# A change to a kernel

A Trainium2 kernel in Tile for eight cores. Each change is traced through the code before it is run; then its result is given, and at the end why.

## The inputs

From the reference program:

~~~python
kernel_name = 'mk_adaln_attn_ffn_d1_seqx_r8_8c3dda'
~~~

The reference program's inputs, by name, type and shape, before any split over the cores:

~~~text
x: bfloat16 [8, 256, 128]
cond_8: bfloat16 [8, 8]
L0_cond_skill_gate: bfloat16 [8, 128, 512]
L0_cond_skill_up: bfloat16 [8, 128, 512]
L0_cond_skill_down: bfloat16 [8, 512, 128]
L0_cond_shared_gate: bfloat16 [128, 512]
L0_cond_shared_up: bfloat16 [128, 512]
L0_cond_shared_down: bfloat16 [512, 128]
L0_attn_Wq: bfloat16 [128, 128]
L0_attn_bq: bfloat16 [128]
L0_attn_Wdown: bfloat16 [128, 32]
L0_attn_bdown: bfloat16 [32]
L0_attn_Wup: bfloat16 [32, 256]
L0_attn_bup: bfloat16 [256]
L0_attn_Wout: bfloat16 [128, 128]
L0_attn_bout: bfloat16 [128]
L0_cond2_W_base: bfloat16 [128, 128]
L0_cond2_b_base: bfloat16 [128]
L0_cond2_As: bfloat16 [8, 16, 128]
L0_cond2_Bs: bfloat16 [8, 128, 16]
L0_ffn_switch_w: bfloat16 [128, 8]
L0_ffn_switch_b: bfloat16 [8]
L0_ffn_w1: bfloat16 [8, 128, 512]
L0_ffn_b1: bfloat16 [8, 512]
L0_ffn_w2: bfloat16 [8, 512, 128]
L0_ffn_b2: bfloat16 [8, 128]
~~~

## The kernel

This version passes the check below.

~~~python
import concourse.bass as bass
from concourse import mybir
F32 = mybir.dt.float32
BF = mybir.dt.bfloat16
F16 = mybir.dt.float16
I32 = mybir.dt.int32
U32 = mybir.dt.uint32
ACT = mybir.ActivationFunctionType
ALU = mybir.AluOpType
AX = mybir.AxisListType
NH_POOL = 5
NEG = -1.0e30
def input_shard_spec():
    b = ("core_a", "core_b", "hbm")
    return {"x": (b, None, None), "cond_8": (b, None)}
def kernel(tc, ins, outs):
    nc = tc.nc
    out = outs[0]
    i = {k.replace("L0_", ""): v for k, v in ins.items()}
    pe, act, dve, pool, sp = nc.tensor, nc.scalar, nc.vector, nc.gpsimd, nc.sync
    with (
        tc.sbuf_pool(name="const", bufs=1) as cp,
        tc.sbuf_pool(name="work", bufs=2) as wp,
        tc.psum_pool(name="pbig", bufs=2) as pb,
        tc.psum_pool(name="pacc", bufs=1) as pa,
    ):
        def big():
            return pb.tile([128, 1024], F32, tag="big", name="big")
        def bank(tag, shape, dt=F32):
            return pa.tile(shape, dt, tag=tag, name="bank" + tag)
        def sb(shape, dt, name):
            return cp.tile(shape, dt, name=name)
        with tc.manual_schedule():
            condb = sb([128, 8], BF, "condb")
            c0row = i["cond_8"][0:1, :]
            sp.dma_start(out=condb[:], in_=c0row.partition_broadcast(128) if hasattr(c0row, "partition_broadcast") else c0row.broadcast(0, 128))
            x = sb([128, 2, 128], BF, "x")
            act.dma_start(out=x[:], in_=i["x"][0].rearrange("(p c) d -> p c d", c=2))
            wg = [sb([128, 512], BF, f"wg{j}") for j in range(3)]
            wu = [sb([128, 512], BF, f"wu{j}") for j in range(3)]
            wd = [sb([128, 4, 128], BF, f"wd{j}") for j in range(3)]
            sp.dma_start(out=wg[0][:], in_=i["cond_shared_gate"][:, :])
            act.dma_start(out=wu[0][:], in_=i["cond_shared_up"][:, :])
            sp.dma_start(out=wd[0][:], in_=i["cond_shared_down"].rearrange("(p c) d -> p c d", c=4))
            wqkv = sb([128, 384], BF, "wqkv")
            act.dma_start(out=wqkv[:, 0:128], in_=i["attn_Wq"][:, :])
            act.preload_act_table(ACT.Gelu_apprx_tanh)
            ident = sb([128, 128], BF, "ident")
            pool.memset(ident[:], 0.0)
            pool.affine_select(out=ident[:], in_=ident[:], compare_op=ALU.not_equal, fill=1.0, base=0, pattern=[[-1, 128]], channel_multiplier=1)
            wdown = sb([128, 32], BF, "wdown")
            pool.dma_start(out=wdown[:], in_=i["attn_Wdown"][:, :])
            wup = sb([32, 256], BF, "wup")
            pool.dma_start(out=wup[:], in_=i["attn_Wup"][:, :])
            bdown = sb([32, 1], BF, "bdown")
            pool.dma_start(out=bdown[:], in_=i["attn_bdown"].rearrange("(p o) -> p o", o=1))
            bup = sb([1, 256], BF, "bup")
            pool.dma_start(out=bup[:], in_=i["attn_bup"].rearrange("(o p) -> o p", o=1))
            def warm(n):
                z = big()
                for _ in range(n):
                    pe.matmul(z[:, 0:512], lhsT=zero[:, 0:128], rhs=zero[:], start=True, stop=True)
            zero = sb([128, 512], BF, "zero")
            dve.memset(zero[:].bitcast(U32), 0)
            ones = sb([1, 128], BF, "ones")
            dve.memset(ones[:], 1.0)
            sel = sb([128, 128], BF, "sel")
            dve.memset(sel[:].bitcast(U32), 0)
            dve.memset(sel[0:1, :], 1.0)
            dve.memset(sel[32:33, :], 1.0)
            bqkv = sb([128, 384], BF, "bqkv")
            dve.memset(bqkv[:].bitcast(U32), 0)
            boutp = sb([128, 128], BF, "boutp")
            dve.memset(boutp[:].bitcast(U32), 0)
            b2p = sb([128, 128], BF, "b2p")
            dve.memset(b2p[:].bitcast(U32), 0)
            bswp = sb([128, 8], BF, "bswp")
            dve.memset(bswp[:].bitcast(U32), 0)
            mpad = []
            for c in range(2):
                m = sb([128, 128], BF, f"mpad{c}")
                dve.memset(m[:].bitcast(U32), 0)
                dve.memset(m[:, 8:9], 1.0)
                mpad.append(m)
            rr_ = {}
            condf = sb([128, 8], F32, "condf")
            dve.tensor_copy(condf[:], condb[:])
            cmax = sb([128, 8], F32, "cmax")
            cidx = sb([128, 8], U32, "cidx")
            dve.max_with_indices(out_max=cmax[:], out_indices=cidx[:], in_=condf[:])
            for j in (1, 2):
                for eng, dst, src in ((sp, wg[j], "cond_skill_gate"), (act, wu[j], "cond_skill_up")):
                    r = eng.value_load(cidx[0:1, j - 1:j], min_val=0, max_val=7)
                    eng.dma_start(out=dst[:], in_=i[src][bass.ds(r, 1), :, :].rearrange("e d f -> (e d) f"))
                    rr_[eng is act, j] = r
            for j, eng in ((1, sp), (2, act)):
                eng.dma_start(out=wd[j][:], in_=i["cond_skill_down"][bass.ds(rr_[eng is act, j], 1), :, :].rearrange("e (p c) d -> (e p) c d", c=4))
            wdif = sb([128, 1], F32, "wdif")
            dve.tensor_sub(wdif[:], cmax[:, 0:1], cmax[:, 1:2])
            wth = sb([128, 1], F32, "wth")
            act.activation(wth[:], wdif[:], ACT.Tanh, scale=0.5)
            wgt = [None, sb([128, 1], F32, "w0"), sb([128, 1], F32, "w1_")]
            warm(5)
            xT_ps = bank("D", [128, 256], BF)
            for c in range(2):
                pe.transpose(xT_ps[:, c * 128:(c + 1) * 128], x[:, c, :], ident[:])
            xT = sb([128, 256], BF, "xT")
            dve.tensor_copy(xT[:], xT_ps[:])
            dve.tensor_scalar(wgt[1][:], wth[:], 0.5, 0.5, ALU.mult, ALU.add)
            dve.tensor_scalar(wgt[2][:], wth[:], -0.5, 0.5, ALU.mult, ALU.add)
            iota8 = sb([128, 8], F32, "iota8")
            pool.iota(iota8[:], pattern=[[1, 8]], base=0, channel_multiplier=0, allow_small_or_imprecise_dtypes=True)
            selm = sb([128, 8, 2], BF, "selm")
            pool.memset(selm[:], 0.0)
            pool.memset(selm[0:8], NEG)
            pool.affine_select(out=selm[0:8], in_=selm[0:8], compare_op=ALU.not_equal, fill=0.0, base=0, pattern=[[-1, 8], [0, 2]], channel_multiplier=1)
            baug = sb([128, 8, 512], BF, "baug")
            pool.tensor_copy(baug[:].bitcast(F32), selm[:].bitcast(F32).broadcast_to([128, 8, 256]))
            bs = sb([128, 8, 16], BF, "bs")
            sp.dma_start(out=bs[:], in_=i["cond2_Bs"].rearrange("e o r -> o e r"))
            wl = sb([128, 1], BF, "wl")
            sp.dma_start(out=wl[:], in_=bass.AP(c0row.tensor, 0, [[1, 8], [0, 16], [1, 1]]))
            wout = sb([128, 128], BF, "wout")
            sp.dma_start(out=wout[:], in_=i["attn_Wout"][:, :])
            as_ = sb([128, 128], BF, "as_")
            sp.dma_start(out=as_[:], in_=i["cond2_As"].rearrange("e r c -> (e r) c"))
            wbase = sb([128, 128], BF, "wbase")
            sp.dma_start(out=wbase[:], in_=i["cond2_W_base"][:, :])
            sp.dma_start(out=bqkv[0:1, 0:128], in_=i["attn_bq"].rearrange("(o p) -> o p", o=1))
            boutc = sb([128, 1], BF, "boutc")
            sp.dma_start(out=boutc[:], in_=i["attn_bout"].rearrange("(p o) -> p o", o=1))
            bbase = sb([128, 1], BF, "bbase")
            sp.dma_start(out=bbase[:], in_=i["cond2_b_base"].rearrange("(p o) -> p o", o=1))
            sww = sb([128, 8], BF, "sww")
            sp.dma_start(out=sww[:], in_=i["ffn_switch_w"][:, :])
            swb = sb([1, 8], BF, "swb")
            sp.dma_start(out=swb[:], in_=i["ffn_switch_b"].rearrange("(o p) -> o p", o=1))
            w1 = sb([128, 8, 512], BF, "w1")
            w1v = i["ffn_w1"].rearrange("e d f -> d e f")
            w2 = sb([128, 8, 4, 128], BF, "w2")
            w2v = i["ffn_w2"].rearrange("e (p c) d -> p e c d", c=4)
            sp.dma_start(out=w1[:], in_=w1v)
            sp.dma_start(out=baug[8:9], in_=i["ffn_b1"].rearrange("(o e) f -> o e f", o=1))
            sp.dma_start(out=w2[:], in_=w2v)
            sp.dma_start(out=boutp[0:1, :], in_=i["attn_bout"].rearrange("(o p) -> o p", o=1))
            sp.dma_start(out=b2p[0:8, :], in_=i["ffn_b2"][:, :])
            cT = [None, None]
            cn = [0, 0]
            parts = {}
            def up(j, c):
                cs = slice(c * 128, (c + 1) * 128)
                gu = big()
                for f in range(4):
                    pe.matmul(gu[:, f * 128:(f + 1) * 128], lhsT=wg[j][:, f::4], rhs=xT[:, cs], start=True, stop=True)
                for f in range(4):
                    pe.matmul(gu[:, 512 + f * 128:512 + (f + 1) * 128], lhsT=wu[j][:, f::4], rhs=xT[:, cs], start=True, stop=True)
                ge = wp.tile([128, 512], F32, name="ge", bufs=3)
                act.activation(ge[:], gu[:, 0:512], ACT.Gelu_apprx_tanh)
                h = wp.tile([128, 512], F32, name="h", bufs=3)
                if j == 0:
                    dve.tensor_mul(h[:], ge[:], gu[:, 512:1024])
                else:
                    dve.scalar_tensor_tensor(h[:], ge[:], wgt[j][:], gu[:, 512:1024], ALU.mult, ALU.mult)
                hh = wp.tile([128, 512], BF, name="hh", bufs=3)
                hl = wp.tile([128, 512], BF, name="hl", bufs=3)
                parts[j, c] = (h, hh, hl)
            def hi(j, c):
                act.copy(parts[j, c][1][:], parts[j, c][0][:])
            def lo(j, c, eng):
                h, hh, hl = parts[j, c]
                eng.tensor_sub(hl[:], h[:], hh[:])
            def down(j, c):
                if cT[c] is None:
                    cT[c] = bank("AB"[c], [128, 128])
                for part in parts[j, c][1:]:
                    for f in range(4):
                        pe.matmul(cT[c][:], lhsT=wd[j][:, f, :], rhs=part[:, f * 128:(f + 1) * 128], start=(cn[c] == 0), stop=(cn[c] == 23))
                        cn[c] += 1
            kview = "p (g d) -> p g d"
            vview = "p (d g) -> p g d"
            def four(t):
                return t.rearrange("p (g two d) -> p g two d", two=2, d=8)
            wdT = sb([32, 128], BF, "wdT")
            wkvlo = sb([128, 256], BF, "wkvlo")
            bkh = [sb([64, 128], BF, "bkhk"), sb([64, 128], BF, "bkhv")]
            fa = {}
            def fold_a(step):
                halves = ((0, kview), (1, vview))
                if step == 0:
                    wdT_ps = bank("C", [32, 128], BF)
                    pe.transpose(wdT_ps[:], wdown[:], ident[:])
                    act.copy(wdT[:], wdT_ps[:])
                    bkv_ps = bank("D", [64, 256])
                    pe.matmul(bkv_ps[:], lhsT=bdown[:].broadcast_to([32, 64]), rhs=wup[:], start=True, stop=False)
                    pe.matmul(bkv_ps[:], lhsT=ones[:, 0:64], rhs=bup[:], start=False, stop=True)
                    fa["bkv"] = four(bkv_ps[:])
                    fa["bkv32"] = four(bkv_ps[32:33, :])
                elif step == 1:
                    for s, rr in halves:
                        act.copy(bkh[s][:].rearrange(rr, d=8), fa["bkv"][:, :, s, :])
                elif step == 2:
                    for s, rr in halves:
                        pool.tensor_copy(bqkv[0:1, 128 + 128 * s:256 + 128 * s], bkh[s][0:1, :])
                        dve.tensor_sub(bqkv[32:33, 128 + 128 * s:256 + 128 * s].rearrange(rr, d=8), fa["bkv32"][:, :, s, :], bkh[s][32:33, :].rearrange(rr, d=8))
                elif step == 3:
                    wkv_ps = bank("C", [128, 256])
                    pe.matmul(wkv_ps[:], lhsT=wdT[:], rhs=wup[:], start=True, stop=True)
                    fa["wkv"] = four(wkv_ps[:])
                    for s, rr in halves:
                        act.copy(wqkv[:, 128 + 128 * s:256 + 128 * s].rearrange(rr, d=8), fa["wkv"][:, :, s, :])
                else:
                    for s, rr in halves:
                        dve.tensor_sub(wkvlo[:, 128 * s:128 * s + 128].rearrange(rr, d=8), fa["wkv"][:, :, s, :], wqkv[:, 128 + 128 * s:256 + 128 * s].rearrange(rr, d=8))
            def pair(ps, shape, name):
                hi_ = sb(shape, BF, name + "h")
                lo_ = sb(shape, BF, name + "l")
                act.copy(hi_[:], ps)
                dve.tensor_sub(lo_[:], ps, hi_[:])
                return hi_, lo_
            fw = {}
            wl2 = sb([128, 1], F32, "wl2")
            bbf = sb([128, 1], F32, "bbf")
            woT = sb([128, 128], BF, "woT")
            bsh = sb([128, 128], BF, "bsh")
            bsl = sb([128, 128], BF, "bsl")
            beff = sb([128, 1], F32, "beff")
            bwh = sb([64, 8], BF, "bwh")
            def fold_0():
                dve.tensor_scalar(wl2[:], wl[:], 2.0, None, ALU.mult)
                bsT_ps = bank("C", [128, 128], BF)
                pe.transpose(bsT_ps[:], bs[:].rearrange("p e r -> p (e r)"), ident[:])
                woT_ps = bank("D", [128, 128], BF)
                pe.transpose(woT_ps[:], wout[:], ident[:])
                act.activation(bsh[:], bsT_ps[:], ACT.Copy, scale=wl2[:])
                dve.scalar_tensor_tensor(bsl[:], bsT_ps[:], wl2[:], bsh[:], ALU.mult, ALU.subtract)
                dve.tensor_copy(woT[:], woT_ps[:])
            def fold_1():
                we_ps = bank("C", [128, 128])
                pe.matmul(we_ps[:], lhsT=wbase[:], rhs=ident[:], start=True, stop=False)
                pe.matmul(we_ps[:], lhsT=as_[:], rhs=bsh[:], start=False, stop=False)
                pe.matmul(we_ps[:], lhsT=as_[:], rhs=bsl[:], start=False, stop=True)
                wo_ps = bank("D", [128, 128])
                pe.matmul(wo_ps[:], lhsT=ident[:], rhs=wbase[:], start=True, stop=False)
                pe.matmul(wo_ps[:], lhsT=bsh[:], rhs=as_[:], start=False, stop=False)
                pe.matmul(wo_ps[:], lhsT=bsl[:], rhs=as_[:], start=False, stop=True)
                fw["we"] = pair(we_ps[:], [128, 128], "we")
                fw["wo"] = pair(wo_ps[:], [128, 128], "wo")
            def fold_2():
                (weh, wel), (woh, wol) = fw["we"], fw["wo"]
                m_ps = bank("C", [128, 129])
                pe.matmul(m_ps[:, 0:128], lhsT=woT[:], rhs=weh[:], start=True, stop=False)
                pe.matmul(m_ps[:, 0:128], lhsT=woT[:], rhs=wel[:], start=False, stop=True)
                pe.matmul(m_ps[:, 128:129], lhsT=weh[:], rhs=boutc[:], start=True, stop=False)
                pe.matmul(m_ps[:, 128:129], lhsT=wel[:], rhs=boutc[:], start=False, stop=True)
                ws_ps = bank("D", [128, 8])
                pe.matmul(ws_ps[:], lhsT=woh[:], rhs=sww[:], start=True, stop=False)
                pe.matmul(ws_ps[:], lhsT=wol[:], rhs=sww[:], start=False, stop=True)
                fw["ws"] = pair(ws_ps[:], [128, 8], "ws")
                fw["m"] = pair(m_ps[:, 0:128], [128, 128], "m")
                dve.tensor_copy(bbf[:], bbase[:])
                act.activation(beff[:], m_ps[:, 128:129], ACT.Identity, bias=bbf[:])
            def fold_3():
                wsh, wsl = fw["ws"]
                ms_ps = bank("C", [128, 8])
                pe.matmul(ms_ps[:], lhsT=woT[:], rhs=wsh[:], start=True, stop=False)
                pe.matmul(ms_ps[:], lhsT=woT[:], rhs=wsl[:], start=False, stop=True)
                bw_ps = bank("D", [64, 8])
                pe.matmul(bw_ps[:], lhsT=boutc[:].broadcast_to([128, 64]), rhs=wsh[:], start=True, stop=False)
                pe.matmul(bw_ps[:], lhsT=boutc[:].broadcast_to([128, 64]), rhs=wsl[:], start=False, stop=False)
                pe.matmul(bw_ps[:], lhsT=bbase[:].broadcast_to([128, 64]), rhs=sww[:], start=False, stop=False)
                pe.matmul(bw_ps[:], lhsT=ones[:, 0:64], rhs=swb[:], start=False, stop=True)
                fw["ms"] = pair(ms_ps[:], [128, 8], "ms")
                act.copy(bwh[:], bw_ps[:])
                dve.tensor_sub(bswp[32:33, :], bw_ps[32:33, :], bwh[32:33, :])
                dve.tensor_copy(bswp[0:1, :], bwh[0:1, :])
            st = {}
            def chl(c):
                chi = wp.tile([128, 128], BF, name="chi")
                clo = wp.tile([128, 128], BF, name="clo")
                act.copy(chi[:], cT[c][:])
                dve.tensor_sub(clo[:], cT[c][:], chi[:])
                st[c] = {"chi": chi, "clo": clo}
            def qkv(c):
                chi, clo = st[c]["chi"], st[c]["clo"]
                q_ps = bank("AB"[c], [128, 384])
                pe.matmul(q_ps[:], lhsT=sel[:], rhs=bqkv[:], start=True, stop=False)
                pe.matmul(q_ps[:], lhsT=chi[:], rhs=wqkv[:], start=False, stop=False)
                pe.matmul(q_ps[:, 128:384], lhsT=chi[:], rhs=wkvlo[:], start=False, stop=False)
                pe.matmul(q_ps[:], lhsT=clo[:], rhs=wqkv[:], start=False, stop=True)
                qk = wp.tile([128, 256], F32, name="qk")
                act.copy(qk[:, 128:256], q_ps[:, 128:256])
                act.copy(qk[:, 0:128], q_ps[:, 0:128])
                st[c].update(q_ps=q_ps, qk=qk)
            def vscale(c, step):
                v_ps = st[c]["q_ps"][:, 256:384]
                if step == 0:
                    vm = wp.tile([128, 1], F32, name="vm")
                    dve.tensor_reduce(vm[:], v_ps, AX.X, ALU.max, apply_absolute_value=True)
                    st[c]["vm"] = vm
                elif step == 1:
                    vm = st[c]["vm"]
                    dve.tensor_scalar(vm[:], vm[:], 1e-30, None, ALU.max)
                elif step == 2:
                    vs = wp.tile([128, 1], F32, name="vs")
                    dve.tensor_scalar(vs[:].bitcast(I32), st[c]["vm"][:].bitcast(I32), 0x7F800000, None, ALU.bitwise_and)
                    dg = wp.tile([128, 128], BF, name="dg")
                    act.activation(dg[:], ident[:], ACT.Copy, scale=vs[:])
                    st[c].update(vs=vs, dg=dg)
                else:
                    vi = wp.tile([128, 1], F32, name="vi")
                    dve.reciprocal(vi[:], st[c]["vs"][:])
                    vv = wp.tile([128, 128], F16, name="vv")
                    act.activation(vv[:], v_ps, ACT.Copy, scale=vi[:])
                    st[c]["vv"] = vv
            hv = 16 - NH_POOL
            def prods(c):
                def views(t):
                    return (t[:, 0:128].rearrange("p (h d) -> p h d", d=8).unsqueeze(2).broadcast_to([128, 16, 16, 8]),
                            t[:, 128:256].rearrange("p (g d) -> p g d", d=8).unsqueeze(1).broadcast_to([128, 16, 16, 8]))
                q4, k4 = views(st[c]["qk"])
                st[c]["ps"] = views(st[c]["q_ps"])[0], k4
                pr = wp.tile([128, 16, 16, 8], F32, name="pr")
                S = wp.tile([128, 16, 16], F32, name="S")
                st[c].update(pr=pr, S=S, q4=q4, k4=k4)
            def score_dve(c, a, b, red):
                pr, S, q4, k4 = (st[c][n] for n in ("pr", "S", "q4", "k4"))
                if red:
                    dve.tensor_reduce(S[:, a:b], pr[:, a:b], AX.X, ALU.add)
                else:
                    if a == 0:
                        q4, k4 = st[c]["ps"]
                    dve.tensor_mul(pr[:, a:b], q4[:, a:b], k4[:, a:b])
            def score_pool(c):
                pr, S, q4, k4 = (st[c][n] for n in ("pr", "S", "q4", "k4"))
                pool.tensor_mul(pr[:, hv:], q4[:, hv:], k4[:, hv:])
                pool.tensor_add(pr[:, hv:, :, 0:4], pr[:, hv:, :, 0:4], pr[:, hv:, :, 4:8])
                pool.tensor_add(pr[:, hv:, :, 0:2], pr[:, hv:, :, 0:2], pr[:, hv:, :, 2:4])
                pool.tensor_add(S[:, hv:], pr[:, hv:, :, 0], pr[:, hv:, :, 1])
            def smax(c, step):
                S = st[c]["S"]
                if step == 0:
                    mx = wp.tile([128, 16], F32, name="mx")
                    dve.tensor_reduce(mx[:], S[:], AX.X, ALU.max)
                    st[c]["mx"] = mx
                else:
                    dve.tensor_sub(S[:], S[:], st[c]["mx"][:].unsqueeze(2).broadcast_to([128, 16, 16]))
                    P = wp.tile([128, 16, 16], F32, name="P")
                    act.activation(P[:], S[:], ACT.Exp, scale=float(1.0 / 8.0 ** 0.5))
                    st[c]["P"] = P
            def weigh(c, step):
                P = st[c]["P"]
                if step == 0:
                    sm = wp.tile([128, 16], F32, name="sm")
                    dve.tensor_reduce(sm[:], P[:], AX.X, ALU.add)
                    st[c]["sm"] = sm
                elif step == 1:
                    sm = st[c]["sm"]
                    dve.reciprocal(sm[:], sm[:])
                elif step == 2:
                    Pn = wp.tile([128, 16, 16], F16, name="Pn")
                    dve.tensor_mul(Pn[:], P[:], st[c]["sm"][:].unsqueeze(2).broadcast_to([128, 16, 16]))
                    pv = wp.tile([128, 16, 8, 16], F16, name="pv")
                    st[c].update(Pn=Pn, pv=pv)
                else:
                    P4 = st[c]["Pn"][:].unsqueeze(2).broadcast_to([128, 16, 8, 16])
                    v4 = st[c]["vv"][:].rearrange("p (d g) -> p d g", d=8).unsqueeze(1).broadcast_to([128, 16, 8, 16])
                    a, b = ((0, 8), (8, 16))[step - 3]
                    dve.tensor_mul(st[c]["pv"][:, a:b], P4[:, a:b], v4[:, a:b])
            def oT(c):
                pv, dg = st[c]["pv"], st[c]["dg"]
                o_ps = bank("AB"[c], [128, 128])
                for g in range(16):
                    pe.matmul(o_ps[:], lhsT=pv[:].rearrange("p h d g -> p (h d) g")[:, :, g], rhs=dg[:], start=(g == 0), stop=(g == 15))
                ohi = wp.tile([128, 128], BF, name="ohi")
                olo = wp.tile([128, 128], BF, name="olo")
                act.copy(ohi[:], o_ps[:])
                dve.tensor_sub(olo[:], o_ps[:], ohi[:])
                st[c].update(ohi=ohi, olo=olo)
            def cond2(c):
                cs = slice(c * 128, (c + 1) * 128)
                ohi, olo = st[c]["ohi"], st[c]["olo"]
                (weh, wel), (mh, ml), (wsh, wsl), (msh, msl) = (fw[n] for n in ("we", "m", "ws", "ms"))
                lg_ps = bank("D", [128, 8])
                pe.matmul(lg_ps[:], lhsT=sel[:], rhs=bswp[:], start=True, stop=False)
                pe.matmul(lg_ps[:], lhsT=xT[:, cs], rhs=wsh[:], start=False, stop=False)
                pe.matmul(lg_ps[:], lhsT=xT[:, cs], rhs=wsl[:], start=False, stop=False)
                tT_ps = bank("C", [128, 128])
                pe.matmul(tT_ps[:], lhsT=weh[:], rhs=xT[:, cs], start=True, stop=False)
                pe.matmul(tT_ps[:], lhsT=wel[:], rhs=xT[:, cs], start=False, stop=False)
                pe.matmul(lg_ps[:], lhsT=ohi[:], rhs=msh[:], start=False, stop=False)
                pe.matmul(lg_ps[:], lhsT=ohi[:], rhs=msl[:], start=False, stop=False)
                pe.matmul(tT_ps[:], lhsT=mh[:], rhs=ohi[:], start=False, stop=False)
                pe.matmul(tT_ps[:], lhsT=ml[:], rhs=ohi[:], start=False, stop=False)
                pe.matmul(lg_ps[:], lhsT=olo[:], rhs=msh[:], start=False, stop=True)
                pe.matmul(tT_ps[:], lhsT=mh[:], rhs=olo[:], start=False, stop=True)
                tT = wp.tile([128, 128], BF, name="tT")
                act.activation(tT[:], tT_ps[:], ACT.Identity, bias=beff[:])
                st[c].update(lg_ps=lg_ps, tT=tT)
            lg = sb([128, 2, 8], F32, "lg")
            lmax = sb([128, 2, 8], F32, "lmax")
            lidx = sb([128, 2, 8], U32, "lidx")
            def route(c, step):
                if step == 0:
                    dve.tensor_copy(lg[:, c, :], st[c]["lg_ps"][:])
                elif step == 1:
                    dve.max(lmax[:, c, :], lg[:, c, :])
                elif step == 2:
                    dve.max_index(lidx[:, c, :], lmax[:, c, :], lg[:, c, :])
                elif step == 3:
                    dve.tensor_tensor(mpad[c][:, 0:8], iota8[:], lidx[:, c, 0:1].broadcast_to([128, 8]), ALU.is_equal)
                    mT_ps = bank("D", [128, 128])
                    pe.matmul(mT_ps[:], lhsT=mpad[c][:], rhs=ident[:], start=True, stop=True)
                    st[c]["mT_ps"] = mT_ps
                else:
                    mT = wp.tile([128, 128], BF, name="mT")
                    dve.tensor_copy(mT[:], st[c]["mT_ps"][:])
                    st[c]["mT"] = mT
            def resid(c):
                ohi, olo, mT = st[c]["ohi"], st[c]["olo"], st[c]["mT"]
                xy = bank("AB"[c], [128, 256])
                pe.matmul(xy[:, 128:256], lhsT=ident[:], rhs=x[:, c, :], start=True, stop=False)
                pe.matmul(xy[:, 128:256], lhsT=ohi[:], rhs=wout[:], start=False, stop=False)
                pe.matmul(xy[:, 128:256], lhsT=olo[:], rhs=wout[:], start=False, stop=False)
                pe.matmul(xy[:, 128:256], lhsT=sel[:], rhs=boutp[:], start=False, stop=True)
                pe.matmul(xy[:, 0:128], lhsT=mT[:], rhs=b2p[:], start=True, stop=False)
                st[c]["xy"] = xy
            def ffn_z(c, e2):
                tT, mT = st[c]["tT"], st[c]["mT"]
                z = big()
                for e in (2 * e2, 2 * e2 + 1):
                    for f in range(4):
                        o = (e - 2 * e2) * 512 + f * 128
                        pe.matmul(z[:, o:o + 128], lhsT=w1[:, e, f::4], rhs=tT[:], start=True, stop=False)
                        pe.matmul(z[:, o:o + 128], lhsT=baug[:, e, f::4], rhs=mT[:], start=False, stop=True)
                hf = wp.tile([128, 1024], BF, name="hf", bufs=3)
                act.activation(hf[:], z[:], ACT.Gelu_apprx_tanh)
                st[c, e2] = hf
            def ffn_y(c, e2):
                hf, xy = st[c, e2], st[c]["xy"]
                for e in (2 * e2, 2 * e2 + 1):
                    for f in range(4):
                        o = (e - 2 * e2) * 512 + f * 128
                        pe.matmul(xy[:, 0:128], lhsT=hf[:, o:o + 128], rhs=w2[:, e, f, :], start=False, stop=(e == 7 and f == 3))
            fin = sb([128, 2, 128], BF, "fin")
            ha, hb = (0, hv // 2), (hv // 2, hv)
            up(0, 0)
            up(0, 1)
            fold_a(0)
            hi(0, 0)
            fold_a(1)
            up(1, 0)
            lo(0, 0, dve)
            hi(0, 1)
            lo(0, 1, pool)
            fold_a(3)
            up(2, 0)
            down(0, 0)
            hi(1, 0)
            lo(1, 0, pool)
            fold_a(2)
            up(1, 1)
            hi(2, 0)
            fold_a(4)
            up(2, 1)
            lo(2, 0, dve)
            down(0, 1)
            down(1, 0)
            hi(1, 1)
            lo(1, 1, pool)
            fold_0()
            down(2, 0)
            chl(0)
            hi(2, 1)
            qkv(0)
            lo(2, 1, dve)
            prods(0)
            down(1, 1)
            score_pool(0)
            score_dve(0, *ha, 0)
            fold_1()
            vscale(0, 0)
            down(2, 1)
            score_dve(0, *ha, 1)
            vscale(0, 1)
            chl(1)
            fold_2()
            qkv(1)
            vscale(0, 2)
            score_dve(0, *hb, 0)
            vscale(0, 3)
            prods(1)
            score_pool(1)
            act.preload_act_table(ACT.Exp)
            score_dve(0, *hb, 1)
            fold_3()
            warm(12)
            smax(0, 0)
            vscale(1, 0)
            smax(0, 1)
            vscale(1, 1)
            score_dve(1, *ha, 0)
            vscale(1, 2)
            weigh(0, 0)
            vscale(1, 3)
            weigh(0, 1)
            score_dve(1, *ha, 1)
            weigh(0, 2)
            weigh(0, 3)
            weigh(0, 4)
            score_dve(1, *hb, 0)
            oT(0)
            cond2(0)
            score_dve(1, *hb, 1)
            route(0, 0)
            smax(1, 0)
            route(0, 1)
            smax(1, 1)
            act.preload_act_table(ACT.Gelu_apprx_tanh)
            route(0, 2)
            route(0, 3)
            weigh(1, 0)
            route(0, 4)
            for k in range(1, 5):
                weigh(1, k)
            ffn_z(0, 0)
            ffn_z(0, 1)
            resid(0)
            ffn_y(0, 0)
            oT(1)
            ffn_z(0, 2)
            cond2(1)
            for k in range(5):
                route(1, k)
            ffn_y(0, 1)
            ffn_z(0, 3)
            ffn_y(0, 2)
            ffn_z(1, 0)
            resid(1)
            ffn_y(0, 3)
            lz = sb([128, 2, 8], F32, "lz")
            dve.tensor_sub(lz[:], lg[:], lmax[:, :, 0:1].broadcast_to([128, 2, 8]))
            th = sb([128, 2, 8], F32, "th")
            act.activation(th[:], lz[:], ACT.Tanh, scale=0.5)
            den = sb([128, 2, 8], F32, "den")
            dve.tensor_scalar(den[:], th[:], -1.0, 1.0, ALU.mult, ALU.add)
            dve.reciprocal(den[:], den[:])
            dve.scalar_tensor_tensor(den[:], th[:], 1.0, den[:], ALU.add, ALU.mult)
            prob = sb([128, 2], F32, "prob")
            dve.tensor_reduce(prob[:], den[:], AX.X, ALU.add)
            dve.reciprocal(prob[:], prob[:])
            def final(c):
                xs = sb([128, 128], F32, f"xs{c}")
                act.copy(xs[:], st[c]["xy"][:, 128:256])
                dve.scalar_tensor_tensor(fin[:, c, :], st[c]["xy"][:, 0:128], prob[:, c:c + 1], xs[:], ALU.mult, ALU.add)
            ffn_z(1, 1)
            ffn_y(1, 0)
            final(0)
            ffn_z(1, 2)
            ffn_y(1, 1)
            ffn_z(1, 3)
            ffn_y(1, 2)
            ffn_y(1, 3)
            final(1)
        every = sb([128, 8, 256], BF, "every")
        with tc.collective(replica_groups=[list(range(8))], shared_outs=[every[:]], sems=1) as cc:
            (recv,) = cc.sems
            cc.remote_dma_broadcast_einops(every[:], fin[:].rearrange("p c d -> p (c d)"), remote_sem=recv, repeat="R p f -> S p R f")
            cc.wait_inc(recv, 16, acquire=[every[:]])
        nc.sync.dma_start(out=out.rearrange("b (p c) d -> p b (c d)", c=2), in_=every[:])
~~~

## The check

Each version is built for the chip and then run in the instruction-level simulator with its race detector on. The run must end, and the outputs must be finite and agree with the reference within bounds. A version can fail by a data race, a semaphore race, a deadlock, NaN or inf, wrong values, a read of memory that it has not written, or a refusal by the build. The simulator fills memory that was never written with NaN and refuses most reads of bytes that still belong to an earlier tile. Tile gives a tile its slot at its first write; tiles of one tag take their slots in the order in which the code first writes them, while other ready work may be reordered; a deadlock over slots is found when the kernel is built. The race detector takes semaphore waits and drains, with what follows from them, as order. Queue order serves between TensorE's matmuls and transposes, except in the row-tile case below; on another engine it does not order a compute instruction's write after an earlier compute instruction's read, whatever the distance. It also counts as data races, when nothing orders them, two engines on one PSUM bank and 32-partition quadrant, reads included; two matmuls from different row tiles of one tiling mode into one bank and quadrant; and two Pool instructions in which different Q7 cores both read or both write the same 16 partitions, the cores being counted from each operand's start partition. A wait on an engine's compute instruction covers its earlier compute instructions. Most reads of SBUF or PSUM bytes last written under another tensor's name are refused, padding included.

## Change 1, to the kernel above

~~~diff
--- before.py
+++ after.py
@@ -1,5 +1,6 @@
 import concourse.bass as bass
 from concourse import mybir
+from concourse.libnrt import PhysicalAddress, get_dma_mask_from_physical, logical_to_physical_core_id
 F32 = mybir.dt.float32
 BF = mybir.dt.bfloat16
 F16 = mybir.dt.float16
@@ -21,6 +22,7 @@
     with (
         tc.sbuf_pool(name="const", bufs=1) as cp,
         tc.sbuf_pool(name="work", bufs=2) as wp,
+        tc.tile_pool(name="dram", bufs=1, space=bass.MemoryType.DRAM) as dp,
         tc.psum_pool(name="pbig", bufs=2) as pb,
         tc.psum_pool(name="pacc", bufs=1) as pa,
     ):
@@ -35,7 +37,7 @@
             c0row = i["cond_8"][0:1, :]
             sp.dma_start(out=condb[:], in_=c0row.partition_broadcast(128) if hasattr(c0row, "partition_broadcast") else c0row.broadcast(0, 128))
             x = sb([128, 2, 128], BF, "x")
-            act.dma_start(out=x[:], in_=i["x"][0].rearrange("(p c) d -> p c d", c=2))
+            act.dma_start(out=x[:], in_=i["x"][0].rearrange("(c p) d -> p c d", c=2))
             wg = [sb([128, 512], BF, f"wg{j}") for j in range(3)]
             wu = [sb([128, 512], BF, f"wu{j}") for j in range(3)]
             wd = [sb([128, 4, 128], BF, f"wd{j}") for j in range(3)]
@@ -56,10 +58,10 @@
             pool.dma_start(out=bdown[:], in_=i["attn_bdown"].rearrange("(p o) -> p o", o=1))
             bup = sb([1, 256], BF, "bup")
             pool.dma_start(out=bup[:], in_=i["attn_bup"].rearrange("(o p) -> o p", o=1))
-            def warm(n):
-                z = big()
+            def warm(n, tag, after=None):
+                z = bank(tag, [128, 512])
                 for _ in range(n):
-                    pe.matmul(z[:, 0:512], lhsT=zero[:, 0:128], rhs=zero[:], start=True, stop=True)
+                    pe.matmul(z[:], lhsT=zero[:, 0:128] if after is None else after, rhs=zero[:], start=True, stop=True)
             zero = sb([128, 512], BF, "zero")
             dve.memset(zero[:].bitcast(U32), 0)
             ones = sb([1, 128], BF, "ones")
@@ -100,7 +102,7 @@
             wth = sb([128, 1], F32, "wth")
             act.activation(wth[:], wdif[:], ACT.Tanh, scale=0.5)
             wgt = [None, sb([128, 1], F32, "w0"), sb([128, 1], F32, "w1_")]
-            warm(5)
+            warm(5, "C")
             xT_ps = bank("D", [128, 256], BF)
             for c in range(2):
                 pe.transpose(xT_ps[:, c * 128:(c + 1) * 128], x[:, c, :], ident[:])
@@ -226,7 +228,6 @@
             beff = sb([128, 1], F32, "beff")
             bwh = sb([64, 8], BF, "bwh")
             def fold_0():
-                dve.tensor_scalar(wl2[:], wl[:], 2.0, None, ALU.mult)
                 bsT_ps = bank("C", [128, 128], BF)
                 pe.transpose(bsT_ps[:], bs[:].rearrange("p e r -> p (e r)"), ident[:])
                 woT_ps = bank("D", [128, 128], BF)
@@ -282,11 +283,11 @@
                 st[c] = {"chi": chi, "clo": clo}
             def qkv(c):
                 chi, clo = st[c]["chi"], st[c]["clo"]
-                q_ps = bank("AB"[c], [128, 384])
-                pe.matmul(q_ps[:], lhsT=sel[:], rhs=bqkv[:], start=True, stop=False)
-                pe.matmul(q_ps[:], lhsT=chi[:], rhs=wqkv[:], start=False, stop=False)
+                q_ps = big()[:, 0:384]
+                pe.matmul(q_ps, lhsT=sel[:], rhs=bqkv[:], start=True, stop=False)
+                pe.matmul(q_ps, lhsT=chi[:], rhs=wqkv[:], start=False, stop=False)
                 pe.matmul(q_ps[:, 128:384], lhsT=chi[:], rhs=wkvlo[:], start=False, stop=False)
-                pe.matmul(q_ps[:], lhsT=clo[:], rhs=wqkv[:], start=False, stop=True)
+                pe.matmul(q_ps, lhsT=clo[:], rhs=wqkv[:], start=False, stop=True)
                 qk = wp.tile([128, 256], F32, name="qk")
                 act.copy(qk[:, 128:256], q_ps[:, 128:256])
                 act.copy(qk[:, 0:128], q_ps[:, 0:128])
@@ -409,21 +410,25 @@
                 elif step == 3:
                     dve.tensor_tensor(mpad[c][:, 0:8], iota8[:], lidx[:, c, 0:1].broadcast_to([128, 8]), ALU.is_equal)
                     mT_ps = bank("D", [128, 128])
-                    pe.matmul(mT_ps[:], lhsT=mpad[c][:], rhs=ident[:], start=True, stop=True)
                     st[c]["mT_ps"] = mT_ps
+                elif step == 4:
+                    pe.matmul(st[c]["mT_ps"][:], lhsT=mpad[c][:], rhs=ident[:], start=True, stop=True)
                 else:
                     mT = wp.tile([128, 128], BF, name="mT")
                     dve.tensor_copy(mT[:], st[c]["mT_ps"][:])
                     st[c]["mT"] = mT
             def resid(c):
-                ohi, olo, mT = st[c]["ohi"], st[c]["olo"], st[c]["mT"]
-                xy = bank("AB"[c], [128, 256])
-                pe.matmul(xy[:, 128:256], lhsT=ident[:], rhs=x[:, c, :], start=True, stop=False)
-                pe.matmul(xy[:, 128:256], lhsT=ohi[:], rhs=wout[:], start=False, stop=False)
-                pe.matmul(xy[:, 128:256], lhsT=olo[:], rhs=wout[:], start=False, stop=False)
-                pe.matmul(xy[:, 128:256], lhsT=sel[:], rhs=boutp[:], start=False, stop=True)
-                pe.matmul(xy[:, 0:128], lhsT=mT[:], rhs=b2p[:], start=True, stop=False)
-                st[c]["xy"] = xy
+                ohi, olo = st[c]["ohi"], st[c]["olo"]
+                xb = bank("C", [128, 128])
+                pe.matmul(xb[:], lhsT=ident[:], rhs=x[:, c, :], start=True, stop=False)
+                pe.matmul(xb[:], lhsT=sel[:], rhs=boutp[:], start=False, stop=False)
+                pe.matmul(xb[:], lhsT=ohi[:], rhs=wout[:], start=False, stop=False)
+                pe.matmul(xb[:], lhsT=olo[:], rhs=wout[:], start=False, stop=True)
+                xs = sb([128, 128], F32, f"xs{c}")
+                dve.tensor_copy(xs[:], xb[:])
+                y = bank("AB"[c], [128, 128])
+                pe.matmul(y[:], lhsT=st[c]["mT"][:], rhs=b2p[:], start=True, stop=False)
+                st[c].update(xs=xs, y=y)
             def ffn_z(c, e2):
                 tT, mT = st[c]["tT"], st[c]["mT"]
                 z = big()
@@ -436,44 +441,45 @@
                 act.activation(hf[:], z[:], ACT.Gelu_apprx_tanh)
                 st[c, e2] = hf
             def ffn_y(c, e2):
-                hf, xy = st[c, e2], st[c]["xy"]
+                hf, y = st[c, e2], st[c]["y"]
                 for e in (2 * e2, 2 * e2 + 1):
                     for f in range(4):
                         o = (e - 2 * e2) * 512 + f * 128
-                        pe.matmul(xy[:, 0:128], lhsT=hf[:, o:o + 128], rhs=w2[:, e, f, :], start=False, stop=(e == 7 and f == 3))
-            fin = sb([128, 2, 128], BF, "fin")
+                        pe.matmul(y[:], lhsT=hf[:, o:o + 128], rhs=w2[:, e, f, :], start=False, stop=(e == 7 and f == 3))
+            fin = [sb([128, 128], BF, "fin0"), sb([128, 128], BF, "fin1")]
             ha, hb = (0, hv // 2), (hv // 2, hv)
             up(0, 0)
             up(0, 1)
             fold_a(0)
             hi(0, 0)
             fold_a(1)
+            lo(0, 0, dve)
             up(1, 0)
-            lo(0, 0, dve)
             hi(0, 1)
             lo(0, 1, pool)
             fold_a(3)
             up(2, 0)
-            down(0, 0)
             hi(1, 0)
             lo(1, 0, pool)
-            fold_a(2)
+            down(0, 0)
             up(1, 1)
             hi(2, 0)
+            lo(2, 0, dve)
+            up(2, 1)
+            fold_a(2)
             fold_a(4)
-            up(2, 1)
-            lo(2, 0, dve)
-            down(0, 1)
             down(1, 0)
             hi(1, 1)
             lo(1, 1, pool)
-            fold_0()
             down(2, 0)
             chl(0)
             hi(2, 1)
             qkv(0)
+            dve.tensor_scalar(wl2[:], wl[:], 2.0, None, ALU.mult)
+            fold_0()
             lo(2, 1, dve)
             prods(0)
+            down(0, 1)
             down(1, 1)
             score_pool(0)
             score_dve(0, *ha, 0)
@@ -493,13 +499,14 @@
             act.preload_act_table(ACT.Exp)
             score_dve(0, *hb, 1)
             fold_3()
-            warm(12)
+            warm(6, "A")
             smax(0, 0)
             vscale(1, 0)
             smax(0, 1)
             vscale(1, 1)
             score_dve(1, *ha, 0)
             vscale(1, 2)
+            warm(6, "A", st[1]["dg"][:])
             weigh(0, 0)
             vscale(1, 3)
             weigh(0, 1)
@@ -508,30 +515,37 @@
             weigh(0, 3)
             weigh(0, 4)
             score_dve(1, *hb, 0)
+            score_dve(1, *hb, 1)
             oT(0)
             cond2(0)
-            score_dve(1, *hb, 1)
-            route(0, 0)
             smax(1, 0)
-            route(0, 1)
             smax(1, 1)
             act.preload_act_table(ACT.Gelu_apprx_tanh)
+            route(0, 0)
+            route(0, 1)
+            weigh(1, 0)
             route(0, 2)
+            weigh(1, 1)
             route(0, 3)
-            weigh(1, 0)
             route(0, 4)
-            for k in range(1, 5):
-                weigh(1, k)
+            weigh(1, 2)
+            route(0, 5)
+            weigh(1, 3)
+            weigh(1, 4)
             ffn_z(0, 0)
             ffn_z(0, 1)
+            oT(1)
             resid(0)
             ffn_y(0, 0)
-            oT(1)
+            cond2(1)
             ffn_z(0, 2)
-            cond2(1)
-            for k in range(5):
-                route(1, k)
             ffn_y(0, 1)
+            route(1, 0)
+            route(1, 1)
+            route(1, 2)
+            route(1, 3)
+            route(1, 4)
+            route(1, 5)
             ffn_z(0, 3)
             ffn_y(0, 2)
             ffn_z(1, 0)
@@ -549,9 +563,7 @@
             dve.tensor_reduce(prob[:], den[:], AX.X, ALU.add)
             dve.reciprocal(prob[:], prob[:])
             def final(c):
-                xs = sb([128, 128], F32, f"xs{c}")
-                act.copy(xs[:], st[c]["xy"][:, 128:256])
-                dve.scalar_tensor_tensor(fin[:, c, :], st[c]["xy"][:, 0:128], prob[:, c:c + 1], xs[:], ALU.mult, ALU.add)
+                dve.scalar_tensor_tensor(fin[c][:], st[c]["y"][:], prob[:, c:c + 1], st[c]["xs"][:], ALU.mult, ALU.add)
             ffn_z(1, 1)
             ffn_y(1, 0)
             final(0)
@@ -561,9 +573,18 @@
             ffn_y(1, 2)
             ffn_y(1, 3)
             final(1)
-        every = sb([128, 8, 256], BF, "every")
-        with tc.collective(replica_groups=[list(range(8))], shared_outs=[every[:]], sems=1) as cc:
-            (recv,) = cc.sems
-            cc.remote_dma_broadcast_einops(every[:], fin[:].rearrange("p c d -> p (c d)"), remote_sem=recv, repeat="R p f -> S p R f")
-            cc.wait_inc(recv, 16, acquire=[every[:]])
-        nc.sync.dma_start(out=out.rearrange("b (p c) d -> p b (c d)", c=2), in_=every[:])
+        land = dp.tile([2, 8, 128, 128], BF, name="land", addr_space="Local")
+        with tc.collective(replica_groups=[list(range(8))], shared_outs=[land[:]], sems=2) as cc:
+            for arm in tc.SwitchCoreId([mybir.EngineType.Pool, mybir.EngineType.SP], n=256):
+                rank = arm.logical % 8
+                here = int(arm) % 128
+                def phys(r):
+                    return logical_to_physical_core_id(arm.logical - rank + r, arm.node_id_4)
+                root = PhysicalAddress.from_phys(phys(0), node_id=arm.node_id_4)
+                for c in range(2):
+                    cc.remote_dma(land[c, rank], fin[c][:], remote_sem=cc.sems[c], pid=root.pnc, routing_id=root.rid, dma_engine_mask=get_dma_mask_from_physical(here, phys(0)))
+                if rank == 0:
+                    total = sum(bin(get_dma_mask_from_physical(phys(r), phys(0))).count("1") for r in range(8))
+                    for c in range(2):
+                        cc.wait_inc(cc.sems[c], total, acquire=[land[c]])
+                        nc.sync.dma_start(out=out.rearrange("b (c p) d -> c b p d", c=2)[c], in_=land[c])
~~~

### Trace

1. Hunks in order.
 - Import of `PhysicalAddress`, `get_dma_mask_from_physical`, `logical_to_physical_core_id`.
 - A DRAM pool `dp`.
 - The `x` load becomes `(c p)`.
 - `warm` takes a tag and an optional `lhsT`, and uses a one-bank tile.
 - `warm(5, "C")`.
 - The `wl2` op leaves `fold_0`.
 - `q_ps` moves from tags A/B to a `big` slot.
 - `route` gains a step.
 - `resid` splits into `xb` (tag C), `xs` (SBUF) and `y` (tags A/B).
 - `ffn_y` writes `y`; `fin` becomes two tiles.
 - The schedule is reordered, with `down(0, 1)` and `fold_0` later.
 - `final` reads `xs` and `y`.
 - The broadcast into `every` becomes two remote DMAs per core into `land` on rank 0, two semaphores, and a store by rank 0 alone.

2. Token order. The load puts row c*128+p at `x[p, c]`. The store puts `land[c]`, indexed [b, p, d], into `out.rearrange("b (c p) d -> c b p d", c=2)[c]`, again row c*128+p. At c=1, p=0 both give row 128. The softmax runs over the 16x16 head grid inside one token, so no step mixes rows. This closes.

3. Slots of `hh` (3). First writes come in the order hi(0,0), (0,1), (1,0), (2,0), (1,1), (2,1). The fourth needs a free slot, and `down(0, 0)` now stands before `hi(2, 0)`, so it takes the slot of (0,0). The fifth, `hi(1, 1)`, comes while (0,1) is still to be read by `down(0, 1)`, which has moved past `prods(0)`. Does this close a cycle through `chl(0)` on ScalarE? A strictly rotating slot would give one: `hi(1, 1)` waits for `down(0, 1)`, which follows `qkv(0)` on TensorE, which needs `chl(0)`, which stands behind `hi(1, 1)`. But slots come from a free pool, and `down(1, 0)` stands before `hi(1, 1)` and frees (1,0). Likewise `down(2, 0)` stands before `hi(2, 1)`. Live at the worst point are (0,1), (1,1), (2,1): three.

4. Slots of `hl` (3). `lo(2, 0, dve)` follows `down(0, 0)`, `lo(1, 1, pool)` follows `down(1, 0)`, and `lo(2, 1, dve)` follows `down(2, 0)`. The same three stay live. For `h`, the fourth write in `up(2, 0)` follows `hi(0, 0)` and `lo(0, 0, dve)`; the fifth follows both readers of (0,1); the sixth follows those of (1,0). No cycle.

5. `big` (2 slots of two banks). The six `gu` tiles are each read inside their own `up`. Then come q(0) and q(1). `ffn_z(0, 0)` needs q(0) finished: its last readers are `vscale(0, 0)` and `vscale(0, 3)`, both earlier. `ffn_z(0, 1)` needs q(1): `score_dve(1, *ha, 0)` and `vscale(1, 3)` are earlier. The old `warm(12)`, which would now want a third slot between them, uses tag A instead. PSUM totals 4 + 4 banks, which is all eight.

6. Tag A: cT(0), warm, warm, o(0), y(0). `chl(0)` reads cT(0) before `warm(6, "A")`; `oT(0)` evacuates o(0) before `resid(0)`. Tag B: cT(1), o(1), y(1). `chl(1)` precedes `oT(1)`, which precedes `resid(1)`. The `cn[1]` counter still runs 0 to 23 over `down(0, 1)`, `down(1, 1)`, `down(2, 1)`, so the start and stop flags are right.

7. Tag C: warm, wdT, wkv, bsT, we, m, ms, tT(0), xb(0), tT(1), xb(1). `fold_a(4)` is the last reader of wkv and stands before `fold_0`. `resid(0)` copies xb(0) to `xs` before `cond2(1)` writes tT(1). Tag D: xT, bkv, woT, wo, ws, bw, lg(0), mT(0), lg(1), mT(1). `fold_a(2)` reads bkv before `fold_0`; `route(0, 5)` reads mT(0) before `cond2(1)`; `route(1, 0)` reads lg(1) before `route(1, 4)`. In each case the release lies ahead in code order.

8. Order of values. `bqkv` is filled by `fold_a(2)`, `wkvlo` by `fold_a(4)`, and both stand before `qkv(0)`. The `wl2` op stands directly before `fold_0`. Mask `mT` of c=1 is made by `route(1, 5)` before `ffn_z(1, 0)`. `hf` (3 slots): the fourth write, `ffn_z(0, 3)`, follows `ffn_y(0, 0)`; the fifth follows `ffn_y(0, 1)`; the sixth follows `ffn_y(0, 2)`.

9. Accumulation. The Trainium skill's PSUM page says that a starting matmul clears the bits of the whole bank on its quadrants. Formerly two groups shared the `xy` bank; now `xb` and `y` are each one group in their own bank. `y` starts with the `mT` by `b2p` matmul, and 32 `ffn_y` matmuls add to it, the stop falling at e=7, f=3. The sum in `xb` has the same four terms as before in another order. `final` has one PSUM tensor input, `y`, with `xs` and `prob` in SBUF: legal on VectorE.

10. The second `warm` takes `st[1]["dg"][:]`, [128,128] BF, written by `vscale(1, 2)` just above. With `vm` finite and floored at 1e-30, `vs` is a finite power of two, so the unread product is zero. `q_ps` is now a slice of a tile; its uses slice, rearrange and read it, and 384 columns from column 0 stay in one bank. SBUF loses `every`, 8*256*2 = 4 KiB per partition, and gains nothing of weight.

11. The gather. Core `rank` writes `land[c, rank]`, a [128,128] block, from `fin[c]` of the same shape and dtype, so destinations are disjoint over 8 ranks and 2 chunks. Each chunk has its own semaphore, so increments of chunk 1 cannot meet the wait for chunk 0. Rank 0 waits for `total`, the summed bit counts of all eight masks, its own included. The skill's DMA page says that every participating engine posts one increment after its data; one per mask bit then gives exactly `total`. The passing code's 16 for eight senders agrees if each used two engines. `here` and `phys(r)` must name the same core for sender and waiter; the helpers' bodies are left out, so this is not decided by a printed line.

12. Is the final read ordered? `cc.wait_inc(cc.sems[c], total, acquire=[land[c]])` stands before the store that reads `land[c]`, in the arm of rank 0, and the switch covers Pool and SP, the engines of the sends and of the store. All 128 rows of all eight blocks are written before the read. `fin` is written by `final` before the collective, and Tile tracks that read.

13. Only rank 0 writes `out`, where formerly every core did. Whether the check reads the other cores' copies is not stated. If it does, unwritten bytes appear there as NaN. The explicit root and the sums over masks fit a result taken from core 0, but no line proves it.

14. Weighing. Slots, banks, values and orders close. The riskiest new access is the store from `land[c]`, closed by the `wait_inc` with `acquire=[land[c]]`. What stays open is the root-only output first, then the mask count. The forecast is a pass, with NaN on other cores' outputs as the next likeliest result.

Verdict before the run: it passes the check (chance of passing: 73 in 100).

### Result

The version passed the check.

## Why change 1 passed

A near version produced NaN or inf:

~~~text
concourse.bass_interp.WorkerFailure: Worker process crashed during simulation: 5 (exit code 1), 7 (exit code 1)
Worker 5 raised bass_rust.NonfiniteError: land_952 has 131072 nan elements, 100%
(The other workers' errors are in this exception's `raised`, and on stderr.)
~~~

From that version to this one:

~~~diff
--- before.py
+++ after.py
@@ -576,5 +576,5 @@
         land = dp.tile([2, 8, 128, 128], BF, name="land", addr_space="Local")
         with tc.collective(replica_groups=[list(range(8))], shared_outs=[land[:]], sems=2) as cc:
-            for arm in tc.SwitchCoreId([mybir.EngineType.Pool], n=256):
+            for arm in tc.SwitchCoreId([mybir.EngineType.Pool, mybir.EngineType.SP], n=256):
                 rank = arm.logical % 8
                 here = int(arm) % 128
@@ -588,4 +588,3 @@
                     for c in range(2):
                         cc.wait_inc(cc.sems[c], total, acquire=[land[c]])
-        for c in range(2):
-            nc.sync.dma_start(out=out.rearrange("b (c p) d -> c b p d", c=2)[c], in_=land[c])
+                        nc.sync.dma_start(out=out.rearrange("b (c p) d -> c b p d", c=2)[c], in_=land[c])
~~~

The easiest place to break is who reads `land`. Every core's DMAs name `pid=root.pnc`, with `root` built from `phys(0)`, so only rank 0's copy is filled; the other seven copies are never written.

The version keeps the store `nc.sync.dma_start(..., in_=land[c])` under `if rank == 0:`, and lists `mybir.EngineType.SP` in the switch, the engine that issues it. In that arm `cc.wait_inc(cc.sems[c], total, acquire=[land[c]])` executes nothing itself: it makes the later read of `land[c]` wait for the count. Both passes over `c` have their own semaphore and slice.

In the near version the two stores stand after the switch, on every core. A read after the join waits for the largest announced count, but a satisfied count does not fill a non-root core's `land`. The simulator fills unwritten memory with NaN. Worker 5 reported 131072 nan elements, 100%: 8*128*128, exactly one `land[c]`. Worker 7 crashed too, its own message not printed; it likely made the same read.

The deciding rule is that a store's read of a never-written bf16 DRAM tile meets the simulator's NaN fill, stated in the check, and is reported at that read, as the message on `land_952` shows, together with the destination in the code. That the outputs of cores other than rank 0 are not needed rests on the pass alone; nothing was run on a chip.

The trace in hindsight. The forecast was right. Step 12 decided the order of the store, and step 13 saw that only rank 0 stores, without saying that the other cores' `land` is empty, which is what makes that restriction necessary.

Step 5 is false: the old `warm(12)` "would now want a third slot between them". The last readers of q(0), `vscale(0, 0)` and `vscale(0, 3)`, precede it, so q(1) alone would hold a slot and one of two would be free.

Step 11 rested on helper bodies left out; the pass supports `total` in this run. The pass also settles the doubt in step 13 about the other cores' `out`.

To carry over. When a broadcast to all cores becomes a gather to one root, check that every read of the landing buffer stands on the root only, since a wait placed for all cores does not fill the others' copies.
